# Share the low-half split of x between the Vector engine and GpSimd, load the first adapter block in two halves, and move one more residual-weight low split to GpSimd

A Trainium2 kernel in raw Bass, reviewed for correctness before it was run.

## The reference

~~~python
import numpy as np
import jax
import jax.numpy as jnp
def _softmax(x, axis=-1):
    return jax.nn.softmax(x, axis=axis)
def _gelu(x):
    return jax.nn.gelu(x, approximate=True)
def _silu(x):
    return jax.nn.silu(x)
def _sigmoid(x):
    return jax.nn.sigmoid(x)
def _layernorm(x, axis=-1, eps=1e-05):
    m = jnp.mean(x, axis=axis, keepdims=True)
    v = jnp.var(x, axis=axis, keepdims=True)
    return (x - m) / jnp.sqrt(v + eps)
def _scatter_add(tgt, idx, src, axis=0):
    return tgt.at[idx].add(src)
def _segment_sum(src, seg, n):
    return jax.ops.segment_sum(src, seg, n)
kernel_name = 'mk_cond_resid_d2_seqx_r4_9ea1a3'
def setup_inputs(seed: int=0):
    np.random.seed(seed)
    _w = jnp.asarray
    def _rec_inputs():
        import jax
        import jax.numpy as jnp
        _rk = jax.random.key(seed)
        x = -7.109e-05 + 0.9999 * jax.random.normal(jax.random.fold_in(_rk, 1), (8, 256, 1024), jnp.float32)
        _lenS = 256 - jax.random.randint(jax.random.fold_in(_rk, 7), (8,), 0, max(1, 256 // 4) + 1, jnp.int32)
        _lenS2 = 256 - jax.random.randint(jax.random.fold_in(_rk, 8), (8,), 0, max(1, 256 // 4) + 1, jnp.int32)
        itok_B_1_14 = jax.random.randint(jax.random.fold_in(_rk, 11), (8,), 1, 15, jnp.int32)
        itok_B_0_7 = jax.random.randint(jax.random.fold_in(_rk, 12), (8,), 0, 8, jnp.int32)
        return (x, itok_B_1_14, itok_B_0_7)
    x, itok_B_1_14, itok_B_0_7 = _rec_inputs()
    def _L0_cond_setup():
        import jax, jax.numpy as jnp
        import numpy as np
        B, S, D_IN = (8, 512, 1024)
        A, D_OUT = (16, 1024)
        key = jax.random.key(seed)
        k1, k2, k3 = jax.random.split(key, 3)
        x = jax.random.normal(k1, (B, S, D_IN), dtype=jnp.float32)
        weight = jax.random.normal(k2, (A, D_OUT, D_IN), dtype=jnp.float32) * 0.02
        adapter_ids = jax.random.randint(k3, (B,), 0, A, dtype=jnp.int64)
        return {'x': x, 'weight': weight, 'adapter_ids': adapter_ids}
    _L0_cond_all = _L0_cond_setup()
    _L0_cond_in = {k: v for k, v in _L0_cond_all.items() if k in ('weight',)}
    del _L0_cond_all
    def _L1_cond_setup():
        import jax, jax.numpy as jnp
        import numpy as np
        TOP_K = 2
        LANG_BIAS = 5.0
        SCALING = 32.0 / 16.0
        LANGUAGE_PAD_ID = -1
        key = jax.random.key(seed)
        ks = jax.random.split(key, 6)
        B, T, D, O, E, R = (4, 512, 1024, 1024, 8, 16)
        x = jax.random.normal(ks[0], (B, T, D), dtype=jnp.float32)
        language_ids = jax.random.randint(ks[1], (B,), 0, E).astype(jnp.int64)
        W = jax.random.normal(ks[2], (O, D), dtype=jnp.float32) * (1.0 / np.sqrt(D))
        Wr = jax.random.normal(ks[3], (E, D), dtype=jnp.float32) * (1.0 / np.sqrt(D))
        A = jax.random.normal(ks[4], (E, R, D), dtype=jnp.float32) * (1.0 / np.sqrt(D))
        Bm = jax.random.normal(ks[5], (O, R), dtype=jnp.float32) * 0.0
        Bm = jnp.broadcast_to(Bm, (E, O, R)) + jax.random.normal(ks[5], (E, O, R), dtype=jnp.float32) * 0.02
        return {'x': x, 'language_ids': language_ids, 'W': W, 'Wr': Wr, 'A': A, 'B': Bm}
    _L1_cond_all = _L1_cond_setup()
    _L1_cond_in = {k: v for k, v in _L1_cond_all.items() if k in ('W', 'Wr', 'A', 'B')}
    del _L1_cond_all
    return {'x': x, 'itok_B_1_14': itok_B_1_14, 'itok_B_0_7': itok_B_0_7, 'L0_cond_weight': _L0_cond_in['weight'], 'L1_cond_W': _L1_cond_in['W'], 'L1_cond_Wr': _L1_cond_in['Wr'], 'L1_cond_A': _L1_cond_in['A'], 'L1_cond_B': _L1_cond_in['B']}
def reference(x, itok_B_1_14, itok_B_0_7, L0_cond_weight, L1_cond_W, L1_cond_Wr, L1_cond_A, L1_cond_B):
    import jax
    import jax.numpy as jnp
    def _L0_cond_ref(x, weight, adapter_ids):
        import jax, jax.numpy as jnp
        import numpy as np
        B, S, D_IN = (8, 512, 1024)
        A, D_OUT = (16, 1024)
        w = weight[adapter_ids]
        return jnp.einsum('bij,bkj->bik', x, w)
    def _L1_cond_ref(x, language_ids, W, Wr, A, B):
        import jax, jax.numpy as jnp
        import numpy as np
        TOP_K = 2
        LANG_BIAS = 5.0
        SCALING = 32.0 / 16.0
        LANGUAGE_PAD_ID = -1
        base = jnp.einsum('btd,od->bto', x, W)
        E = Wr.shape[0]
        logits = jnp.einsum('btd,ed->bte', x.astype(jnp.float32), Wr.astype(jnp.float32))
        expert_targets = language_ids
        valid = expert_targets >= 0
        tgt = jnp.where(valid, expert_targets, 0)
        bias = jax.nn.one_hot(tgt, E, dtype=logits.dtype) * LANG_BIAS
        bias = jnp.where(valid[:, None], bias, 0.0)
        logits = logits + bias[:, None, :]
        topw, topi = jax.lax.top_k(logits, TOP_K)
        weights = jax.nn.softmax(topw, axis=-1)
        gates = jnp.sum(jax.nn.one_hot(topi, E, dtype=weights.dtype) * weights[..., None], axis=-2)
        gates = gates.astype(x.dtype)
        h = jnp.einsum('btd,erd->bter', x, A)
        lora_out = jnp.einsum('bter,bte,eor->bto', h, gates, B)
        return base + SCALING * lora_out
    x = x + _L0_cond_ref(x, L0_cond_weight, itok_B_1_14)
    x = x + _L1_cond_ref(x, itok_B_0_7, L1_cond_W, L1_cond_Wr, L1_cond_A, L1_cond_B)
    return x
_drawn_inputs = setup_inputs
def setup_inputs(seed=0):
    import zlib
    import numpy as np
    out = dict(_drawn_inputs(seed))
    spreads = {}
    factors = {'L1_cond_Wr': 2.95}
    for name, (base, spread) in spreads.items():
        noise = np.random.default_rng([zlib.crc32(name.encode()), seed]).standard_normal(out[name].shape)
        drawn = base * np.exp(spread * noise) if base else spread * noise
        out[name] = jnp.asarray(drawn.astype(out[name].dtype))
    for name, factor in factors.items():
        out[name] = (out[name] * factor).astype(out[name].dtype)
    return out
~~~

## The kernel before

This version passed the check below.

~~~python
from contextlib import ExitStack
import concourse.bass as bass
from concourse import mybir
F32 = mybir.dt.float32
F32R = mybir.dt.float32r
I32 = mybir.dt.int32
U32 = mybir.dt.uint32
ALU = mybir.AluOpType
ACT = mybir.ActivationFunctionType
P = 128
NB = 8
TOK = 256
D = 1024
K = D // P
OT = D // P
NE = 8
R = 16
ER = NE * R
NT = TOK // P
LANG_BIAS = 5.0
SEG_AT = [0, 392, 776]
SEG_N = [392, 384, 384]
OUT_AT = [0, 256, 640]
OUT_N = [256, 384, 384]
ROW = sum(SEG_N)
A_AT = 256
R_AT = A_AT + ER
RES = 4
RAW = 4
HL = 4
XP = 4
LOW_BY_GPSIMD = (0, 4, 6, K)
AH = 2
WARM = 14
STEPS = 9
def build(nc, xT, adapter_ids, lang_ids, w_adapt, w_res, b_lora, out):
    with ExitStack() as ctx:
        def sb(name, shape, dt=F32):
            return ctx.enter_context(nc.sbuf_tensor(name, shape, dt))
        def sem(name):
            return ctx.enter_context(nc.semaphore(name))
        w_hl = sb("w_hl", [P, K, 2, ROW], F32R)
        b_hl = sb("b_hl", [P, 2, D], F32R)
        a_raw = sb("a_raw", [P, RAW, K * P])
        a_hl = sb("a_hl", [P, HL, 2, K * P], F32R)
        x_raw = sb("x_raw", [P, K, TOK])
        x_hl = sb("x_hl", [P, K, 2, TOK], F32R)
        y_tmp = sb("y_tmp", [P, 2, TOK])
        y_h = sb("y_h", [P, K, TOK], F32R)
        y_l = sb("y_l", [P, K, TOK], F32R)
        res_raw = sb("res_raw", [P, RES, ROW])
        out_sb = sb("out_sb", [P, NT, D])
        zeros = sb("zeros", [P, 512], mybir.dt.bfloat16)
        ident = sb("ident", [P, P])
        iota8 = sb("iota8", [P, NE])
        iota_be = sb("iota_be", [P, NB, NE])
        lang_sb = sb("lang_sb", [P, NB], I32)
        bias = sb("bias", [P, NB * NE])
        logits = sb("logits", [P, NE])
        top = sb("top", [P, 8])
        top_at = sb("top_at", [P, 8], U32)
        spare = sb("spare", [P, 1])
        e2 = sb("e2", [P, 1])
        half = sb("half", [P, 1])
        p1 = sb("p1", [P, 1])
        p2 = sb("p2", [P, 1])
        g1 = sb("g1", [P, NE])
        g2 = sb("g2", [P, NE])
        gate = sb("gate", [P, NE])
        hg = sb("hg", [P, ER])
        hgT_h = sb("hgT_h", [P, P], F32R)
        hgT_l = sb("hgT_l", [P, P], F32R)
        acc1 = ctx.enter_context(nc.psum_tensor("acc1", [P, 2, 512], F32))
        acc2 = ctx.enter_context(nc.psum_tensor("acc2", [P, NT, 3, 512], F32))
        lang_in = sem("lang_in")
        x_in = [sem(f"x_in{i}") for i in range(XP)]
        a_in = [sem(f"a_in{i}") for i in range(RAW)]
        zeros_set = sem("zeros_set")
        res_in = [sem(f"res_in{i}") for i in range(RES)]
        consts = sem("consts")
        bias_done = sem("bias_done")
        res_diag = sem("res_diag")
        res_high = sem("res_high")
        res_split = [sem(f"res_split{j}") for j in range(K + 1)]
        x_high = sem("x_high")
        x_split = sem("x_split")
        a_high = sem("a_high")
        a_split = sem("a_split")
        s1_done = sem("s1_done")
        y_part = sem("y_part")
        y_sum = sem("y_sum")
        y_high = sem("y_high")
        y_split = sem("y_split")
        seg0_done = sem("seg0_done")
        step = sem("step")
        exp_done = sem("exp_done")
        hg_done = sem("hg_done")
        hgT_done = sem("hgT_done")
        hgT_high = sem("hgT_high")
        hgT_split = sem("hgT_split")
        lora_done = sem("lora_done")
        evac = [sem(f"evac{t}") for t in range(NT)]
        stored = [sem(f"stored{t}") for t in range(NT)]
        def res_parts(j):
            if j < K:
                return w_hl[:, j, 0, :], w_hl[:, j, 1, :], ROW
            return b_hl[:, 0, :], b_hl[:, 1, :], D
        block = ctx.enter_context(nc.Block())
        @block.sync
        def _(sp):
            def load_x(b, pieces=range(XP)):
                for i in pieces:
                    ks = slice(i * K // XP, (i + 1) * K // XP)
                    sp.dma_start(x_raw[:, ks, :], xT[b, :, ks, :]).then_inc(x_in[i], 16)
            def load_a(b, a_id, o):
                if not (isinstance(b, int) and o < RAW):
                    sp.wait_ge(a_split, (b * OT + o - RAW + 1) * AH)
                sp.dma_start(a_raw[:, o % RAW, :], w_adapt[a_id, o]).then_inc(a_in[o % RAW], 16)
            def load_res(j):
                if j >= RES:
                    sp.wait_ge(res_split[j - RES], 1)
                if j < K:
                    sp.dma_start(res_raw[:, j % RES, :], w_res[j]).then_inc(res_in[j % RES], 16)
                else:
                    sp.dma_start(res_raw[:, j % RES, 0:D], b_lora).then_inc(res_in[j % RES], 16)
            def adapter(b):
                return sp.value_load(adapter_ids[0:1, bass.ds(b, 1)], min_val=0, max_val=w_adapt.shape[0] - 1)
            load_x(0, [0])
            a_id = adapter(0)
            load_a(0, a_id, 0)
            load_x(0, range(1, XP))
            for o in range(1, 6):
                load_a(0, a_id, o)
            load_res(0)
            load_a(0, a_id, 6)
            load_res(1)
            sp.dma_start(lang_sb[:], lang_ids).then_inc(lang_in, 16)
            load_a(0, a_id, 7)
            for j in range(2, K + 1):
                load_res(j)
            with sp.Fori(1, NB) as b:
                a_id = adapter(b)
                for o in range(RAW):
                    load_a(b, a_id, o)
                sp.wait_ge(y_sum, b * OT)
                load_x(b)
                for o in range(RAW, OT):
                    load_a(b, a_id, o)
        @block.gpsimd
        def _(pool):
            nc.gpsimd.memset(ident[:], 0.0).then_inc(consts, 1)
            pool.wait_ge(consts, 1)
            nc.gpsimd.affine_select(out=ident[:], in_=ident[:], compare_op=ALU.not_equal, fill=1.0, base=0,
                                    pattern=[[-1, P]], channel_multiplier=1).then_inc(consts, 1)
            nc.gpsimd.iota(iota8[:], pattern=[[1, NE]], base=0, channel_multiplier=0,
                           allow_small_or_imprecise_dtypes=True).then_inc(consts, 1)
            nc.gpsimd.iota(iota_be[:], pattern=[[0, NB], [1, NE]], base=0, channel_multiplier=0,
                           allow_small_or_imprecise_dtypes=True).then_inc(consts, 1)
            pool.wait_ge(consts, 4)
            def add_identity(j):
                pool.wait_ge(res_in[j % RES], 16 * (j // RES + 1))
                at = j * P if j * P < OUT_N[0] else SEG_AT[1] - OUT_AT[1] + j * P
                diag = res_raw[:, j % RES, at:at + P]
                nc.gpsimd.tensor_tensor(diag, diag, ident[:], ALU.add).then_inc(res_diag, 1)
            def low_res(j):
                pool.wait_ge(res_high, j + 1)
                high, low, n = res_parts(j)
                nc.gpsimd.tensor_tensor(low, res_raw[:, j % RES, 0:n], high.bitcast(F32),
                                        ALU.subtract).then_inc(res_split[j], 1)
            add_identity(0)
            add_identity(1)
            low_res(0)
            for j in range(2, 6):
                add_identity(j)
            low_res(4)
            add_identity(6)
            add_identity(7)
            low_res(6)
            low_res(K)
        @block.scalar
        def _(act):
            def high_x(b, pieces=range(XP)):
                for i in pieces:
                    ks = slice(i * K // XP, (i + 1) * K // XP)
                    act.wait_ge(x_in[i], 16 * b + 16)
                    if i == 0 and not (isinstance(b, int) and b == 0):
                        act.wait_ge(s1_done, b * OT)
                    nc.scalar.copy(x_hl[:, ks, 0, :], x_raw[:, ks, :]).then_inc(x_high, 1)
            def high_a(b, o):
                act.wait_ge(a_in[o % RAW], 16 * (b * (OT // RAW) + o // RAW + 1))
                if not (isinstance(b, int) and b == 0 and o < HL):
                    act.wait_ge(s1_done, b * OT + o - HL + 1)
                for h in range(AH):
                    at = slice(h * K * P // AH, (h + 1) * K * P // AH)
                    nc.scalar.copy(a_hl[:, o % HL, 0, at], a_raw[:, o % RAW, at]).then_inc(a_high, 1)
            def high_res(j):
                if j < K:
                    act.wait_ge(res_diag, j + 1)
                else:
                    act.wait_ge(res_in[j % RES], 16 * (j // RES + 1))
                high, _, n = res_parts(j)
                nc.scalar.copy(high, res_raw[:, j % RES, 0:n]).then_inc(res_high, 1)
            def stage1(b, first=False):
                for o in range(OT):
                    if first and o == 0:
                        high_a(b, HL - 1)
                    if o + HL < OT:
                        high_a(b, o + HL)
                    act.wait_ge(y_sum, b * OT + o + 1)
                    nc.scalar.copy(y_h[:, o, :], y_tmp[:, o % 2, :]).then_inc(y_high, 1)
                    if first and o >= 1:
                        high_res(o - 1)
                if first:
                    for j in range(OT - 1, K + 1):
                        high_res(j)
            def weight_of_second(b, t):
                act.wait_ge(step, STEPS * (b * NT + t) + 2)
                nc.scalar.activation(e2[:], top[:, 0:1], ACT.Exp, bias=top[:, 1:2],
                                     scale=-1.0).then_inc(exp_done, 1)
            def high_hgT(b, t):
                act.wait_ge(hgT_done, b * NT + t + 1)
                nc.scalar.copy(hgT_h[:], acc1[:, t, 0:P]).then_inc(hgT_high, 1)
            def result(b, t):
                if not (isinstance(b, int) and b == 0):
                    act.wait_ge(stored[t], b * 32)
                for s in range(3):
                    act.wait_ge(lora_done, (b * NT + t) * 3 + s + 1)
                    at = slice(OUT_AT[s], OUT_AT[s] + OUT_N[s])
                    nc.scalar.copy(out_sb[:, t, at], acc2[:, t, s, 0:OUT_N[s]]).then_inc(evac[t], 1)
                    if s > 0:
                        part = slice(0, OUT_AT[2]) if s == 1 else at
                        act.wait_ge(evac[t], b * 3 + s + 1)
                        act.dma_start(out[b, t * P:(t + 1) * P, part], out_sb[:, t, part]).then_inc(stored[t], 16)
            def stage2(b, last=False):
                if not last:
                    for o in range(HL):
                        high_a(b + 1, o)
                weight_of_second(b, 0)
                high_hgT(b, 0)
                if not last:
                    high_x(b + 1, range(XP // 2))
                weight_of_second(b, 1)
                high_hgT(b, 1)
                if not last:
                    high_x(b + 1, range(XP // 2, XP))
                result(b, 0)
                result(b, 1)
            high_x(0, [0])
            high_a(0, 0)
            high_x(0, range(1, XP))
            for o in range(1, HL - 1):
                high_a(0, o)
            stage1(0, first=True)
            stage2(0)
            with act.Fori(1, NB - 1) as b:
                stage1(b)
                stage2(b)
            stage1(NB - 1)
            stage2(NB - 1, last=True)
            for t in range(NT):
                act.wait_ge(stored[t], 32 * NB)
        @block.vector
        def _(dve):
            def low_x(b, pieces=range(XP)):
                for i in pieces:
                    ks = slice(i * K // XP, (i + 1) * K // XP)
                    dve.wait_ge(x_high, b * XP + i + 1)
                    nc.vector.tensor_tensor(x_hl[:, ks, 1, :], x_raw[:, ks, :], x_hl[:, ks, 0, :].bitcast(F32),
                                            ALU.subtract).then_inc(x_split, 1)
            def low_a(b, o):
                for h in range(AH):
                    at = slice(h * K * P // AH, (h + 1) * K * P // AH)
                    dve.wait_ge(a_high, (b * OT + o) * AH + h + 1)
                    nc.vector.tensor_tensor(a_hl[:, o % HL, 1, at], a_raw[:, o % RAW, at],
                                            a_hl[:, o % HL, 0, at].bitcast(F32), ALU.subtract).then_inc(a_split, 1)
            def low_res(j):
                dve.wait_ge(res_high, j + 1)
                high, low, n = res_parts(j)
                nc.vector.tensor_tensor(low, res_raw[:, j % RES, 0:n], high.bitcast(F32),
                                        ALU.subtract).then_inc(res_split[j], 1)
            def stage1(b, first=False):
                for o in range(OT):
                    y = y_tmp[:, o % 2, :]
                    dve.wait_ge(s1_done, b * OT + o + 1)
                    nc.vector.tensor_tensor(y, acc1[:, o % 2, 0:TOK], x_raw[:, o, :], ALU.add).then_inc(y_part, 1)
                    dve.wait_ge(y_part, b * OT + o + 1)
                    nc.vector.tensor_tensor(y, acc1[:, o % 2, TOK:2 * TOK], y, ALU.add).then_inc(y_sum, 1)
                    if first and o == 0:
                        low_a(b, HL - 1)
                    if o + HL < OT:
                        low_a(b, o + HL)
                    dve.wait_ge(y_high, b * OT + o + 1)
                    nc.vector.tensor_tensor(y_l[:, o, :], y, y_h[:, o, :].bitcast(F32),
                                            ALU.subtract).then_inc(y_split, 1)
                    if first and o >= 2 and o - 2 not in LOW_BY_GPSIMD:
                        low_res(o - 2)
                if first:
                    for j in range(OT - 2, K):
                        if j not in LOW_BY_GPSIMD:
                            low_res(j)
            def gates(b, t):
                base = STEPS * (b * NT + t)
                dve.wait_ge(seg0_done, b * NT + t + 1)
                nc.vector.tensor_tensor(logits[:], acc2[:, t, 0, R_AT:R_AT + NE],
                                        bias[:, bass.ds(b * NE, NE)], ALU.add).then_inc(step, 1)
                dve.wait_ge(step, base + 1)
                nc.vector.memset(spare[:], 0.0)
                nc.vector.max(top[:], logits[:]).then_inc(step, 1)
                dve.wait_ge(step, base + 2)
                nc.vector.memset(spare[:], 0.0)
                nc.vector.max_index(top_at[:], top[:], logits[:]).then_inc(step, 1)
                dve.wait_ge(exp_done, b * NT + t + 1)
                nc.vector.tensor_scalar(half[:], e2[:], 1.0, 0.5, ALU.add, ALU.mult).then_inc(step, 1)
                dve.wait_ge(step, base + 4)
                nc.vector.reciprocal(p1[:], half[:]).then_inc(step, 1)
                dve.wait_ge(step, base + 5)
                nc.vector.tensor_tensor(p2[:], p1[:], e2[:], ALU.mult).then_inc(step, 1)
                nc.vector.scalar_tensor_tensor(out=g1[:], in0=iota8[:], scalar=top_at[:, 0:1],
                                               in1=p1[:].to_broadcast([P, NE]), op0=ALU.is_equal,
                                               op1=ALU.mult).then_inc(step, 1)
                dve.wait_ge(step, base + 6)
                nc.vector.scalar_tensor_tensor(out=g2[:], in0=iota8[:], scalar=top_at[:, 1:2],
                                               in1=p2[:].to_broadcast([P, NE]), op0=ALU.is_equal,
                                               op1=ALU.mult).then_inc(step, 1)
                dve.wait_ge(step, base + 8)
                nc.vector.tensor_tensor(gate[:], g1[:], g2[:], ALU.add).then_inc(step, 1)
                dve.wait_ge(step, base + 9)
                nc.vector.tensor_tensor(hg[:].rearrange("p (e r) -> p e r", e=NE),
                                        acc2[:, t, 0, A_AT:A_AT + ER].rearrange("p (e r) -> p e r", e=NE),
                                        gate[:].rearrange("p (e r) -> p e r", r=1).to_broadcast([P, NE, R]),
                                        ALU.mult).then_inc(hg_done, 1)
            def low_hgT(b, t):
                dve.wait_ge(hgT_high, b * NT + t + 1)
                nc.vector.tensor_tensor(hgT_l[:], acc1[:, t, 0:P], hgT_h[:].bitcast(F32),
                                        ALU.subtract).then_inc(hgT_split, 1)
            def stage2(b, last=False):
                if not last:
                    for o in range(HL):
                        low_a(b + 1, o)
                gates(b, 0)
                low_hgT(b, 0)
                if not last:
                    low_x(b + 1, range(XP // 2))
                gates(b, 1)
                low_hgT(b, 1)
                if not last:
                    low_x(b + 1, range(XP // 2, XP))
            nc.vector.memset(zeros[:], 0.0).then_inc(zeros_set, 1)
            low_x(0, [0])
            low_a(0, 0)
            low_x(0, range(1, XP))
            for o in range(1, HL - 1):
                low_a(0, o)
            stage1(0, first=True)
            dve.wait_ge(consts, 4)
            dve.wait_ge(lang_in, 16)
            nc.vector.tensor_tensor(bias[:].rearrange("p (b e) -> p b e", b=NB), iota_be[:],
                                    lang_sb[:].rearrange("p (b e) -> p b e", e=1).to_broadcast([P, NB, NE]),
                                    ALU.is_equal).then_inc(bias_done, 1)
            dve.wait_ge(bias_done, 1)
            nc.vector.tensor_scalar(bias[:], bias[:], LANG_BIAS, None, ALU.mult).then_inc(bias_done, 1)
            dve.wait_ge(bias_done, 2)
            stage2(0)
            with dve.Fori(1, NB - 1) as b:
                stage1(b)
                stage2(b)
            stage1(NB - 1)
            stage2(NB - 1, last=True)
        @block.tensor
        def _(pe):
            def stage1(b):
                for o in range(OT):
                    if o >= 2:
                        pe.wait_ge(y_sum, b * OT + o - 1)
                    for k in range(K):
                        if k % (K // AH) == 0:
                            pe.wait_ge(a_split, (b * OT + o) * AH + k // (K // AH) + 1)
                        if o == 0 and k % (K // XP) == 0:
                            pe.wait_ge(x_split, b * XP + k // (K // XP) + 1)
                        ko = slice(k * P, (k + 1) * P)
                        nc.tensor.matmul(acc1[:, o % 2, :], a_hl[:, o % HL, 0, ko],
                                         x_hl[:, k, :, :].rearrange("p h n -> p (h n)"),
                                         start=(k == 0), stop=False)
                        last = nc.tensor.matmul(acc1[:, o % 2, 0:TOK], a_hl[:, o % HL, 1, ko],
                                                x_hl[:, k, 0, :], start=False, stop=(k == K - 1))
                    last.then_inc(s1_done, 1)
            def project(t, k, segs):
                tok = slice(t * P, (t + 1) * P)
                for y, h in ((y_h, 0), (y_h, 1), (y_l, 0)):
                    for s in segs:
                        last = nc.tensor.matmul(acc2[:, t, s, 0:SEG_N[s]], y[:, k, tok],
                                                w_hl[:, k, h, SEG_AT[s]:SEG_AT[s] + SEG_N[s]],
                                                start=(k == 0 and y is y_h and h == 0),
                                                stop=(k == K - 1 and y is y_l))
                        if s == 0:
                            last0 = last
                return last0 if 0 in segs else last
            def turn(b, t):
                pe.wait_ge(hg_done, b * NT + t + 1)
                nc.tensor.transpose(acc1[:, t, 0:P], hg[:], ident[:]).then_inc(hgT_done, 1)
            def lora(b, t):
                pe.wait_ge(hgT_split, b * NT + t + 1)
                pe.wait_ge(res_split[K], 1)
                for s in range(3):
                    for g, h in ((hgT_h, 0), (hgT_h, 1), (hgT_l, 0)):
                        last = nc.tensor.matmul(acc2[:, t, s, 0:OUT_N[s]], g[:],
                                                b_hl[:, h, OUT_AT[s]:OUT_AT[s] + OUT_N[s]],
                                                start=False, stop=(g is hgT_l), skip_group_check=True)
                    last.then_inc(lora_done, 1)
            def stage2(b):
                for k in range(K):
                    pe.wait_ge(y_split, b * OT + k + 1)
                    pe.wait_ge(res_split[k], 1)
                    last = project(0, k, range(3))
                last.then_inc(seg0_done, 1)
                for k in range(K):
                    last = project(1, k, [0])
                last.then_inc(seg0_done, 1)
                turn(b, 0)
                for k in range(K):
                    project(1, k, [1])
                lora(b, 0)
                turn(b, 1)
                for k in range(K):
                    project(1, k, [2])
                lora(b, 1)
            pe.wait_ge(zeros_set, 1)
            for _ in range(WARM):
                nc.tensor.matmul(acc2[:, 0, 0, :], zeros[:, 0:P], zeros[:], start=True, stop=True)
            with pe.Fori(0, NB) as b:
                stage1(b)
                stage2(b)
def kernel(x, itok_B_1_14, itok_B_0_7, L0_cond_weight, L1_cond_W, L1_cond_Wr, L1_cond_A, L1_cond_B):
    import numpy as np
    import concourse.bacc as bacc
    from concourse.bass_utils import run_bass_kernel_spmd
    x, weight, W, Wr, A, B = (np.asarray(a) for a in (x, L0_cond_weight, L1_cond_W, L1_cond_Wr, L1_cond_A, L1_cond_B))
    n_adapters = weight.shape[0]
    xT = x.transpose(0, 2, 1).reshape(NB, K, P, TOK).transpose(0, 2, 1, 3)
    w_adapt = weight.reshape(n_adapters, OT, P, K, P).transpose(0, 1, 4, 3, 2).reshape(n_adapters, OT, P, K * P)
    WT = W.T
    cut = OUT_N[0]
    w_res = np.concatenate([WT[:, :cut], A.reshape(ER, D).T, Wr.T, WT[:, cut:]], axis=1).reshape(K, P, ROW)
    b_lora = B.transpose(0, 2, 1).reshape(ER, D)
    arrays = {
        "xT": xT,
        "adapter_ids": np.asarray(itok_B_1_14).reshape(1, NB),
        "lang_ids": np.broadcast_to(np.asarray(itok_B_0_7), (P, NB)),
        "w_adapt": w_adapt,
        "w_res": w_res,
        "b_lora": b_lora,
    }
    arrays = {name: np.ascontiguousarray(a) for name, a in arrays.items()}
    nc = bacc.Bacc("TRN2", target_bir_lowering=False, num_devices=1)
    aps = [nc.dram_tensor(name, a.shape, mybir.dt.from_np(a.dtype), kind="ExternalInput").ap()
           for name, a in arrays.items()]
    out = nc.dram_tensor("out", (NB, TOK, D), F32, kind="ExternalOutput").ap()
    build(nc, *aps, out)
    got = run_bass_kernel_spmd(nc, [arrays], core_ids=[0])
    return got.results[0]["out"]
~~~

## The change

The first batch should reach its matmuls sooner, and the Vector engine should have less to do in every batch. GpSimd takes over the low parts of the last two x pieces, with one completion semaphore per producing engine, and runs a loop over batches 1 to 7. The first adapter block arrives as two DMAs, so ScalarE can begin rounding its first half while the second is in flight. The low split of residual block 1 also moves from the Vector engine to GpSimd.

~~~diff
--- before.py
+++ after.py
@@ -28,9 +28,10 @@
 RES = 4
 RAW = 4
 HL = 4
 XP = 4
-LOW_BY_GPSIMD = (0, 4, 6, K)
+XV = 2
+LOW_BY_GPSIMD = (0, 1, 4, 6, K)
 AH = 2
 WARM = 14
 STEPS = 9
 def build(nc, xT, adapter_ids, lang_ids, w_adapt, w_res, b_lora, out):
@@ -82,9 +83,10 @@
         res_diag = sem("res_diag")
         res_high = sem("res_high")
         res_split = [sem(f"res_split{j}") for j in range(K + 1)]
         x_high = sem("x_high")
-        x_split = sem("x_split")
+        x_split = [sem("x_split_vector"), sem("x_split_gpsimd")]
+        a_first = sem("a_first")
         a_high = sem("a_high")
         a_split = sem("a_split")
         s1_done = sem("s1_done")
         y_part = sem("y_part")
@@ -126,9 +128,10 @@
             def adapter(b):
                 return sp.value_load(adapter_ids[0:1, bass.ds(b, 1)], min_val=0, max_val=w_adapt.shape[0] - 1)
             load_x(0, [0])
             a_id = adapter(0)
-            load_a(0, a_id, 0)
+            sp.dma_start(a_raw[:, 0, 0:K * P // AH], w_adapt[a_id, 0, :, 0:K * P // AH]).then_inc(a_first, 16)
+            sp.dma_start(a_raw[:, 0, K * P // AH:], w_adapt[a_id, 0, :, K * P // AH:]).then_inc(a_in[0], 16)
             load_x(0, range(1, XP))
             for o in range(1, 6):
                 load_a(0, a_id, o)
             load_res(0)
@@ -156,8 +159,14 @@
                            allow_small_or_imprecise_dtypes=True).then_inc(consts, 1)
             nc.gpsimd.iota(iota_be[:], pattern=[[0, NB], [1, NE]], base=0, channel_multiplier=0,
                            allow_small_or_imprecise_dtypes=True).then_inc(consts, 1)
             pool.wait_ge(consts, 4)
+            def low_x(b):
+                for i in range(XV, XP):
+                    ks = slice(i * K // XP, (i + 1) * K // XP)
+                    pool.wait_ge(x_high, b * XP + i + 1)
+                    nc.gpsimd.tensor_tensor(x_hl[:, ks, 1, :], x_raw[:, ks, :], x_hl[:, ks, 0, :].bitcast(F32),
+                                            ALU.subtract).then_inc(x_split[1], 1)
             def add_identity(j):
                 pool.wait_ge(res_in[j % RES], 16 * (j // RES + 1))
                 at = j * P if j * P < OUT_N[0] else SEG_AT[1] - OUT_AT[1] + j * P
                 diag = res_raw[:, j % RES, at:at + P]
@@ -166,18 +175,23 @@
                 pool.wait_ge(res_high, j + 1)
                 high, low, n = res_parts(j)
                 nc.gpsimd.tensor_tensor(low, res_raw[:, j % RES, 0:n], high.bitcast(F32),
                                         ALU.subtract).then_inc(res_split[j], 1)
+            low_x(0)
             add_identity(0)
             add_identity(1)
             low_res(0)
-            for j in range(2, 6):
+            add_identity(2)
+            low_res(1)
+            for j in range(3, 6):
                 add_identity(j)
             low_res(4)
             add_identity(6)
             add_identity(7)
             low_res(6)
             low_res(K)
+            with pool.Fori(1, NB) as b:
+                low_x(b)
         @block.scalar
         def _(act):
             def high_x(b, pieces=range(XP)):
                 for i in pieces:
@@ -186,13 +200,16 @@
                     if i == 0 and not (isinstance(b, int) and b == 0):
                         act.wait_ge(s1_done, b * OT)
                     nc.scalar.copy(x_hl[:, ks, 0, :], x_raw[:, ks, :]).then_inc(x_high, 1)
             def high_a(b, o):
-                act.wait_ge(a_in[o % RAW], 16 * (b * (OT // RAW) + o // RAW + 1))
+                first = isinstance(b, int) and b == 0 and o == 0
+                act.wait_ge(a_first, 16) if first else act.wait_ge(a_in[o % RAW], 16 * (b * (OT // RAW) + o // RAW + 1))
                 if not (isinstance(b, int) and b == 0 and o < HL):
                     act.wait_ge(s1_done, b * OT + o - HL + 1)
                 for h in range(AH):
                     at = slice(h * K * P // AH, (h + 1) * K * P // AH)
+                    if first and h == 1:
+                        act.wait_ge(a_in[0], 16)
                     nc.scalar.copy(a_hl[:, o % HL, 0, at], a_raw[:, o % RAW, at]).then_inc(a_high, 1)
             def high_res(j):
                 if j < K:
                     act.wait_ge(res_diag, j + 1)
@@ -260,14 +277,14 @@
             for t in range(NT):
                 act.wait_ge(stored[t], 32 * NB)
         @block.vector
         def _(dve):
-            def low_x(b, pieces=range(XP)):
+            def low_x(b, pieces=range(XV)):
                 for i in pieces:
                     ks = slice(i * K // XP, (i + 1) * K // XP)
                     dve.wait_ge(x_high, b * XP + i + 1)
                     nc.vector.tensor_tensor(x_hl[:, ks, 1, :], x_raw[:, ks, :], x_hl[:, ks, 0, :].bitcast(F32),
-                                            ALU.subtract).then_inc(x_split, 1)
+                                            ALU.subtract).then_inc(x_split[0], 1)
             def low_a(b, o):
                 for h in range(AH):
                     at = slice(h * K * P // AH, (h + 1) * K * P // AH)
                     dve.wait_ge(a_high, (b * OT + o) * AH + h + 1)
@@ -339,17 +356,15 @@
                         low_a(b + 1, o)
                 gates(b, 0)
                 low_hgT(b, 0)
                 if not last:
-                    low_x(b + 1, range(XP // 2))
+                    low_x(b + 1)
                 gates(b, 1)
                 low_hgT(b, 1)
-                if not last:
-                    low_x(b + 1, range(XP // 2, XP))
             nc.vector.memset(zeros[:], 0.0).then_inc(zeros_set, 1)
             low_x(0, [0])
             low_a(0, 0)
-            low_x(0, range(1, XP))
+            low_x(0, range(1, XV))
             for o in range(1, HL - 1):
                 low_a(0, o)
             stage1(0, first=True)
             dve.wait_ge(consts, 4)
@@ -367,17 +382,22 @@
             stage1(NB - 1)
             stage2(NB - 1, last=True)
         @block.tensor
         def _(pe):
+            def wait_x(b, i):
+                if i < XV:
+                    pe.wait_ge(x_split[0], b * XV + i + 1)
+                else:
+                    pe.wait_ge(x_split[1], b * (XP - XV) + i - XV + 1)
             def stage1(b):
                 for o in range(OT):
                     if o >= 2:
                         pe.wait_ge(y_sum, b * OT + o - 1)
                     for k in range(K):
                         if k % (K // AH) == 0:
                             pe.wait_ge(a_split, (b * OT + o) * AH + k // (K // AH) + 1)
                         if o == 0 and k % (K // XP) == 0:
-                            pe.wait_ge(x_split, b * XP + k // (K // XP) + 1)
+                            wait_x(b, k // (K // XP))
                         ko = slice(k * P, (k + 1) * P)
                         nc.tensor.matmul(acc1[:, o % 2, :], a_hl[:, o % HL, 0, ko],
                                          x_hl[:, k, :, :].rearrange("p h n -> p (h n)"),
                                          start=(k == 0), stop=False)
~~~

## The check

The check is the build for the chip, then a run in the instruction-level simulator with its race detector on. The run must end, and the outputs must be finite and agree with the reference within bounds. The ways it can end:

A. it passes
B. a data race: two accesses to the same memory (SBUF, PSUM or DRAM) that nothing orders, a PSUM bank conflict among them
C. a semaphore race: a wait that different increments can meet, or an increment or clear that is not ordered with a wait and can change what the wait sees
D. deadlock or hang: instructions wait on each other for ever, whether the build finds the cycle, the simulator stops, or the run times out
E. NaN or inf turns up in an output or on the way
F. wrong values: finite, but they differ from the reference by more than the check allows
G. a read of memory that was never written or still holds another tile's data, or an access out of bounds
H. the build refuses the kernel: no space, an operand or instruction that the hardware rules do not allow, or a check of the builder such as low-precision accumulation
I. the chip stops the program with an error

## The review, before the run

**x_hl low halves, pieces 2 and 3.** The writer is now GpSimd and the reader is PE.
- Read after write: PE waits `x_split[1] >= b * (XP - XV) + i - XV + 1`, so 2b+1 and 2b+2. GpSimd adds 2 in `low_x(0)` and 2 in each of seven trips of `pool.Fori(1, NB)`. The total is 16, and PE's last wait is 16.
- The Vector half sends `x_split[0]` 1+1 for batch 0, 2 in `stage2(0)`, and 2 in each of six trips. That is also 16, against a last wait of 7*2+2 = 16.
- Each semaphore is raised only by `tensor_tensor` instructions of one engine, so here different increments cannot satisfy the same wait.
- Write after read: GpSimd waits `x_high >= b * XP + i + 1`. ScalarE increments that only after its `s1_done >= b * OT` wait at piece 0, so PE has finished the previous batch.

**x_raw reuse.** GpSimd now reads x_raw, yet SP still waits only on `y_sum`.
- The chain holds: GpSimd read, `x_split[1]`, PE at o=0, `s1_done`, Vector, `y_sum >= b*OT`, then `load_x(b)`.
- Vector's residual add reads pieces 2 and 3 without waiting on `x_high` for them. Its `s1_done` wait covers this, because PE consumed every piece before the first `s1_done`.
- ScalarE's next overwrite of the high half is ordered after GpSimd's read through the same `s1_done`.

**What the old x_split ordered incidentally.** PE used to wait for a Vector increment that followed `low_hgT(b, 1)`; now it does not.
- acc1 reuse is still covered by PE's own `hgT_split` wait in `lora(b, 1)`.
- The acc2 logits and `hg` reads are covered by `hg_done`.
- acc2 evacuation is covered by the unchanged path through `y_high` and `y_split`.

**First adapter block.** The two DMAs write disjoint columns 0:512 and 512:1024.
- `high_a(0, 0)` waits `a_first >= 16` for the first half and `a_in[0] >= 16` before the second.
- Block 4 reuses the slot only after `a_split >= 2`, which follows both copies and both subtractions. Its DMA then brings `a_in[0]` to 32, which is what `high_a(0, 4)` expects. Later counts are unchanged.

**GpSimd order in the prologue (deadlock).**
- `low_x(0)` needs x_high 3 and 4. ScalarE reaches these with only x DMAs and the first adapter block, so there is no tie to residual loads.
- `low_res(1)` needs `res_high >= 2`. ScalarE's `high_res(1)` needs `res_diag >= 2`, issued earlier by GpSimd.
- `add_identity(2)` needs `load_res(2)`, which sits behind `load_a(0, a_id, 7)` and `a_split >= 8`. That needs the first `s1_done`, hence `x_split[1]`, already issued.
- `add_identity(4)` needs `load_res(4)`, gated by `res_split[0]`. `add_identity(5)` needs `load_res(5)`, gated by `res_split[1]`. Both low splits precede them in GpSimd order.
- `add_identity(6)` and `add_identity(7)` need Vector's `low_res(2)` and `low_res(3)`, at o=4 and o=5, and those need only res_high 3 and 4.
- `low_res(K)` needs `load_res(8)`, gated by `res_split[4]`, which `low_res(4)` has already signalled.
- The GpSimd loop starts after this. Nothing in batch 0 needs GpSimd's `low_x` of batch 1.

**Block 1 ownership.** Index 1 is in `LOW_BY_GPSIMD`, so Vector skips it. `res_split[1]` gets exactly one increment.

**Build and numerics.**
- The GpSimd subtraction uses the dtypes of the existing `low_res` (F32 inputs, F32R output) on a [128, 2, 256] pattern. All operands are in SBUF, so the PSUM notes in the Trainium skill (PSUM — Partial Sum Buffer) do not bar GpSimd.
- Register-valued waits of this form already run in other engines' loops.
- No buffer is added, and two more semaphores leave the count near 50.
- The arithmetic is the same subtraction and rounding, so top-2 choices should not move.

**Least trust:** the x_raw refill, where SP waits on no GpSimd signal and depends on the chain through PE and Vector. Every link is a semaphore wait in the code.

Chances: A 93%, B 2%, C 1%, D 1%, E 0.3%, F 1%, G 0.4%, H 1%, I 0.3%.

Forecast: A.

## The result

The version passed the check.

## Why

The version passed. No run with a part left out is shown, so the slips named below are worked out from the code and were not run.

**Two producers of the x low halves.** Vector makes pieces 0 and 1, and GpSimd makes pieces 2 and 3. Each engine has its own semaphore in `x_split = [sem("x_split_vector"), sem("x_split_gpsimd")]`.
- PE's `wait_x` asks for 2b+1 and 2b+2 on each. Both semaphores end at 16: Vector adds 2 for batch 0, 2 in `stage2(0)` and 2 in each of six loop trips. GpSimd adds 2 in `low_x(0)` and 2 in each of seven trips.
- Had both engines raised one semaphore under the old count, pieces 0 and 2 could have met the wait meant for piece 1. Vector does `low_a(0, 0)` between pieces 0 and 1, so GpSimd could well get ahead.

**Reuse of x_raw and x_hl.** SP refills x_raw after `sp.wait_ge(y_sum, b * OT)`, with no direct signal from GpSimd.
- The order runs from GpSimd's read to `x_split[1]`, PE's wait at o = 0, `s1_done`, Vector's `y_sum`, and SP.
- GpSimd may overwrite the low halves because it waits for `x_high`. ScalarE raises that for a later batch only after `act.wait_ge(s1_done, b * OT)`.
- Vector no longer waits on `x_high` for pieces 2 and 3 before adding them as the residual. Its `s1_done` wait covers this, since PE has consumed all four pieces by then.
- Without PE's wait on `x_split[1]`, the two x_raw chains (the refill and Vector's residual read) would lose their GpSimd link, and PE could read low halves that were not ready.

**Place of `low_x(0)` in GpSimd's stream.** It stands before `add_identity(0)` and depends only on x DMAs, the first adapter block and ScalarE.
- Had it stood after `low_res(0)`, GpSimd would have waited there for `res_high` 1.
- ScalarE reaches `high_res(0)` only at o = 1, after `y_sum` 2. That needs `s1_done`, and PE would have been waiting for `x_split[1]`: a deadlock.

**Place of `low_res(1)`.** `load_res(5)` waits for `res_split[1]`, and `add_identity(5)` waits for that load.
- `low_res(1)` comes before the loop `for j in range(3, 6)`, so the signal precedes the need. After that loop, GpSimd would have waited on itself through SP.
- It needs `res_high` 2, hence `res_diag` 2, which GpSimd has already raised.
- Vector skips block 1 through `LOW_BY_GPSIMD`, so there is one writer and one increment.

**The halved first block.** The halves are columns 0:512 and 512:1024, with `a_first` for one and `a_in[0]` for the other.
- ScalarE waits for `a_in[0]` before copying the second half. Block 4's load waits for `a_split` 2, then brings `a_in[0]` to 32, as `high_a(0, 4)` expects.
- Had both halves raised `a_in[0]`, it would have stood at 32 before block 4 arrived, and that wait could have passed early.

**The dropped incidental order.** PE formerly waited for Vector increments that came after `low_hgT(b, 1)`. For acc1, `pe.wait_ge(hgT_split, b * NT + t + 1)` in `lora` still orders the reuse.

The pass does not show which link the race detector relied on, and nothing shown gives a time for either version.

## On a chip

Whether GpSimd on silicon rounds the float32r output as the simulator does is left open; no chip run is shown, and the version before already relied on this in `low_res`. Speed is open too: the Trainium skill (SBUF — State Buffer) states that a Vector instruction with two SBUF inputs contends with a GpSimd instruction that reads SBUF, and the moved subtraction is of that kind on GpSimd while Vector keeps issuing such subtractions.

## The review in hindsight

The forecast was right. The step that decided it was tracing the x_raw refill, where the new reader gives its overwriter no direct signal (as with ScalarE's overwrite of the x high halves): "The chain holds: GpSimd read, `x_split[1]`, PE at o=0, `s1_done`, Vector, `y_sum >= b*OT`, then `load_x(b)`."

Two other steps mattered. The review asked what the old single `x_split` had ordered by accident and found another wait for each use it listed. It also checked most of the waits in GpSimd's prologue against SP's load gates, which closed the deadlock question for `low_res(1)`.

No flaw bears on the outcome, though "so PE has finished the previous batch" should say stage 1 of that batch, which is the PE work that reads x_hl. The remark that `low_x(0)` has "no tie to residual loads" is correct, but it stops short of saying that a place before `low_res(0)` is required: after it the same code would have hung, by the wait chain in the code.

## What to carry to other kernels

When part of a producer's work moves to another engine, give each producer its own semaphore and recount its increments over the prologue and every loop trip against the consumer's waits. Then list what the old waits also ordered: refills of the source buffer, other readers that relied on the moved wait, and reuse of accumulators. Place the moved work in the new engine's stream by checking every wait ahead of it for a path back to its own signal. When a load is cut in two, give each part in flight its own semaphore, since the Trainium skill (DMA: Bandwidth & Descriptors) states that a wait on a shared one can pass before the earlier transfer has landed.
